# A change to a kernel

A Trainium2 kernel in raw Bass. Each change is traced through the code before it is run; then its result is given, and at the end why.

## The inputs

From the reference program:

~~~python
kernel_name = 'mk_conv_preact_d4_conv_nhwc128_r2_ac10bd'
~~~

The reference program's inputs, by name, type and shape:

~~~text
x: float32 [1, 192, 192, 64]
L0_conv_norm_w: float32 [64]
L0_conv_norm_b: float32 [64]
L0_conv_left_w: float32 [64, 64]
L0_conv_left_b: float32 [64]
L0_conv_right_w: float32 [64, 64]
L0_conv_right_b: float32 [64]
L0_conv_lgate_w: float32 [64, 64]
L0_conv_lgate_b: float32 [64]
L0_conv_rgate_w: float32 [64, 64]
L0_conv_rgate_b: float32 [64]
L0_conv_ogate_w: float32 [64, 64]
L0_conv_ogate_b: float32 [64]
L0_conv_ton_w: float32 [64]
L0_conv_ton_b: float32 [64]
L0_conv_out_w: float32 [64, 64]
L0_conv_out_b: float32 [64]
L1_conv_ln1_g: float32 [64]
L1_conv_ln1_b: float32 [64]
L1_conv_W_proj: float32 [64, 256]
L1_conv_W_gate: float32 [64, 64]
L1_conv_ln2_g: float32 [64]
L1_conv_ln2_b: float32 [64]
L1_conv_W_ab: float32 [64, 64]
L2_conv_ln_w: float32 [64]
L2_conv_ln_b: float32 [64]
L2_conv_w1: float32 [512, 64]
L2_conv_w2: float32 [64, 256]
L3_conv_mask: float32 [1, 192, 192]
L3_conv_norm_g: float32 [64]
L3_conv_norm_b: float32 [64]
L3_conv_norm_out_g: float32 [64]
L3_conv_norm_out_b: float32 [64]
L3_conv_Wa: float32 [64, 64]
L3_conv_ba: float32 [64]
L3_conv_Wb: float32 [64, 64]
L3_conv_bb: float32 [64]
L3_conv_Wga: float32 [64, 64]
L3_conv_bga: float32 [64]
L3_conv_Wgb: float32 [64, 64]
L3_conv_bgb: float32 [64]
L3_conv_Wo: float32 [64, 64]
L3_conv_bo: float32 [64]
L3_conv_Wgo: float32 [64, 64]
L3_conv_bgo: float32 [64]
~~~

## The kernel

This version passes the check below. Parts that the changes do not touch are left out, as marked.

~~~python
from contextlib import ExitStack
import numpy as np
import concourse.bass as bass
from concourse import mybir
F32 = mybir.dt.float32
BF16 = mybir.dt.bfloat16
ALU = mybir.AluOpType
ACT = mybir.ActivationFunctionType
AX = mybir.AxisListType
P = 128
N = 192
C = 64
U = 8
ROW = U * C
TILES = N * N // (P * U)
# ... lines 16 to 19 left out
GPQ = GROUPS // QUARTERS
GN_COUNT = float(N * N * 2)
GN_EPS = 1e-5
LN_EPS = 1e-5
ROOT_C = 8.0
PAIRS = U // 2
# ... lines 26 to 28 left out
PROJ = 5 * C
BLK = 8
# ... lines 31 to 33 left out
HID = 256
FP8_MAX = 448.0
SPLIT = float(2 ** 20)
SUBNORMAL = 1.5 * 2.0 ** 14
TRIANGLES = {0: 0, 1: 1, 3: 2}
LAST = 3
FIRST = 2
RING = 4
WHOLE = [(0, 1), (1, 6), (6, 12), (12, 18), (18, 24), (24, 30), (30, 36)]
SUM_PARTS = [(0, 4), (4, 8), (8, 12), (12, 16), (16, 36)]
X_LOADS, RES_LOADS, X_STORES = (1, 2, 1, 1), (2, 3, 0, 2), (2, 1, 1, 1)
DVE_TOKENS = {(0, 0): 3, (0, 1): 2, (1, 0): 3, (1, 1): 2, (2, 0): 1, (3, 0): 2, (3, 1): 2}
def pipeline(eng, stages, n=TILES, t0=0):
    leads = [stage[0] for stage in stages]
    turn = RING if any(len(stage) > 2 for stage in stages) else 2
    first, start, end = t0 - max(leads), t0 + 2 - min(leads), t0 + n - min(leads)
    turns = 0
    def step(i, buffer, which):
        for lead, f, *ring in stages:
            if which(lead):
                t, m = i(lead), buffer + lead
                f(t, m % 2, m % RING) if ring else f(t, m % 2)
    def peeled(i):
        step(lambda lead: i + lead, i, lambda lead: t0 <= i + lead < t0 + n)
    for i in range(first, start):
        peeled(i)
    if turns:
        with eng.Fori(start, start + turn * (turns - 1) + 1, turn) as i:
            for j in range(turn):
                step(lambda lead: i + (j + lead), start + j, lambda lead: True)
    for i in range(start + turn * turns, end):
        peeled(i)
def wait_free(eng, semaphore, value):
    if not (isinstance(value, int) and value <= 0):
        eng.wait_ge(semaphore, value)
def build(nc, x_in, weights, biases, norms, mask, mlp_norm, w1, w2, out, layers=4):
    with ExitStack() as ctx:
        def sb(name, shape, dt=F32):
            return ctx.enter_context(nc.sbuf_tensor(name, shape, dt))
        def sem(name):
            return ctx.enter_context(nc.semaphore(name))
# ... lines 75 to 78 left out
        work = sb("work", [P, 11264])
        def part(buf, lo, n, bufs=2):
            return buf[:, lo:lo + n * bufs].rearrange("p (b f) -> p b f", b=bufs)
        xin, _, _, xn, xnT = (part(work, 1024 * k, ROW) for k in range(5))
        normed = part(work, 1024, ROW, RING)
        sig = part(work, 6144, U * 3 * C)
        wbias = work[:, 9216:9216 + 3 * (PROJ + C)].rearrange("p (q e) -> p q e", q=3)
        w_out = work[:, 10368:10368 + 2 * C]
        b_rows = work[:, 0:B_SLOTS * BLK * N].rearrange("p (b s k n) -> p b s k n", b=B_SLOTS, s=2, k=BLK // 2)
        xres, gate = part(work, 0, ROW, RING), part(work, 8192, ROW, RING)
        xn_out = part(work, 2048, ROW, RING)
        xnew, shifted, squares = (part(work, 5120 + 1024 * k, ROW) for k in range(3))
# ... lines 91 to 97 stand in the diff
        scaled = part(wide, 8192, U * HID)
        magic = part(wide, 12288, U * HID // 2).bitcast(BF16)
        relu_a = part(wide, 16384, 2 * HID)
# ... lines 101 to 106 stand in the diff
        fold_tmp = wide[:, 24576:24576 + PROJ + C]
        ident = sb("ident", [P, P])
# ... lines 109 to 114 stand in the diff
        mlp_wb = sb("mlp_wb", [P, 2, C])
        mask_sb = sb("mask_sb", [P, COLS])
        mask_t = sb("mask_t", [P, 2, U])
        stats = sb("stats", [P, 2, PAIRS, 6])
        ln_s = sb("ln_s", [P, 2, 3, U])
        VAR, RSTD, SHIFT = range(3)
# ... lines 121 to 126 stand in the diff
        anchor = sb("anchor", [P, C])
        gn_mean = sb("gn_mean", [P, C])
        gn_rstd = sb("gn_rstd", [P, C])
        gn_s = sb("gn_s", [P, 8, GROUPS])
        gn_roots = sb("gn_roots", [P, GROUPS])
        w1s = sb("w1s", [P, 3, 2 * HID], BF16)
        w2s = sb("w2s", [P, 3, 2 * C], BF16)
        ps = ctx.enter_context(nc.psum_tensor("ps", [P, 8, 512], F32))
# ... lines 135 to 140 stand in the diff
         s_quant, s_quant_abs, s_quant_pe, s_wscale,
         x_loaded,
         x_centred,
         x_scaled,
         ln_step,
# ... lines 146 to 166 left out
         sq_ready,
         sums_ready,
         input_acc, input_summed,
# ... lines 170 to 183 stand in the diff
        res_loaded = [res_loaded] + [sem(f"sem_res_{k}") for k in range(1, RING)]
        x_whole = [sem(f"sem_whole_{k}") for k in range(len(WHOLE))]
# ... lines 186 to 195 stand in the diff
            return (n - b) * (each // 2) + each
        def tile_landed(dmas, l, t, b, ring=2):
            each = 16 * dmas[l]
            return (t - b) * (each // ring) + (each + all_landed(dmas, l, ring))
        def all_landed(dmas, l, ring=2):
            return TILES // ring * 16 * sum(dmas[:l])
        def tokens(ap):
            return ap.rearrange("p (u c) -> p u c", c=C)
        def over_tokens(ap):
            return ap.unsqueeze(1).to_broadcast([P, U, C])
        def over_channels(ap):
            return ap.unsqueeze(2).to_broadcast([P, U, C])
# ... lines 208 to 219 left out
        def _(sp):
# ... lines 221 to 254 left out
            sp.dma_start(x_all[:, 0, :], x_in[0]).then_inc(x_whole[0], 16)
            sp.dma_start(wfold[:], weights).then_inc(s_params, 16)
            sp.dma_start(nrm[:], norms).then_inc(s_params, 16)
            sp.dma_start(wbias, biases.partition_broadcast(P)).then_inc(s_params, 16)
            sp.dma_start(mlp_wb[:], mlp_norm.partition_broadcast(P)).then_inc(s_params, 16)
            sp.dma_start(mask_sb[:], mask).then_inc(s_params, 16)
            sp.wait_ge(s_const, 1)
            sp.dma_start(wq_raw[:, 0:512], w1).then_inc(s_params, 16)
            sp.dma_start(wq_raw[0:C, 512:768], w2).then_inc(s_params, 16)
# ... lines 264 to 270 stand in the diff
                wait_free(sp, xnew_ready, x_base(l) + t - 3)
                for dst, src in rows_of(xres[:, r, :], x_source(l, t, part_b)):
                    sp.dma_start(dst, src).then_inc(res_loaded[r], 16)
                sp.dma_start(gate[:, r, :], gate_dram[TILES * q + t]).then_inc(res_loaded[r], 16)
            def load_residual_mlp(l, t, b):
                wait_free(sp, xnew_ready, x_base(l) + t - 1)
                for dst, src in rows_of(xres_m[:, b, :], x_source(l, t, False)):
                    sp.dma_start(dst, src).then_inc(mres_loaded[b], 16)
            def transpose_q(t, b):
                sp.wait_ge(hq_ready, t + 1)
                sp.dma_start_transpose(q_all[:, t, :, :], q_in[:, b, :]).then_inc(qT_ready[b], 16)
# ... lines 282 to 316 left out
            for b in range(2):
                sp.wait_ge(xnew_stored[b], all_landed(X_STORES, layers))
                sp.wait_ge(gate_stored[b], 8 * TILES * tri_before[layers])
        @block.gpsimd
        def _(pool):
            pool.memset(wq_raw[:, 512:768], 0.0).then_inc(s_const, 1)
            pool.memset(ident[:], 0.0).then_inc(s_const, 1)
# ... lines 324 to 331 stand in the diff
            def shift(src, r, b):
                wait_free(pool, sums_ready, r - 1)
                pool.tensor_tensor(tokens(shifted[:, b, :]), tokens(src), over_tokens(anchor[:]), ALU.subtract)\
                    .then_inc(shift_ready, 1)
            def shift_input(t, b):
                pool.tensor_tensor(tokens(whole_tile(t)), tokens(whole_tile(t)), over_tokens(anchor[:]), ALU.subtract)\
                    .then_inc(shift_ready, 1)
            pool.wait_ge(anchor_ready, 1)
            for k, (lo, hi) in enumerate(WHOLE):
                pool.wait_ge(x_whole[k], 16)
                pipeline(pool, [(0, shift_input)], hi - lo, lo)
            def group_rstd(l):
                pool.wait_ge(gn_var, l + 1)
                pool.tensor_tensor(gn_s[:, 6, 0:GPQ], gn_s[:, 7, 0:GPQ], half_power[:, 0:GPQ], ALU.pow).then_inc(gn_pow, 1)
            def centre(l, t, b, r):
                if isinstance(t, int) and t < FIRST:
                    return
# ... lines 349 to 366 stand in the diff
                pool.tensor_tensor(ln_s[:, b, RSTD, :], ln_s[:, b, VAR, :], half_power[:, 0:U], ALU.pow)\
                    .then_inc(rstd_ready, 1)
            def update_mlp(l, t, b):
                pool.wait_ge(prod_ready, x_base(l) + t + 1)
                wait_free(pool, xnew_stored[b], tile_landed(X_STORES, l, t - 2, b))
                pool.tensor_tensor(xnew[:, b, :], prod_m[:, b, :], xres_m[:, b, :], ALU.add).then_inc(xnew_ready, 1)
# ... lines 373 to 384 stand in the diff
                                    (5, lambda t, b, r: centre(l, t, b, r), RING),
                                    (3, lambda t, b: token_rstd(l, 0, t, b))])
# ... lines 387 to 395 stand in the diff
        def _(dve):
            dve.wait_ge(anchor_sum, 1)
            dve.tensor_reduce(gn_s[:, 7, :], ps[:, 0, :].rearrange("p (u g e) -> p g u e", u=U, e=2), AX.XY, ALU.add)\
                .then_inc(anchor_step, 1)
            dve.wait_ge(anchor_step, 1)
            dve.tensor_scalar(anchor[:].rearrange("p (g e) -> p g e", e=2),
                              gn_s[:, 7, :].unsqueeze(2).to_broadcast([P, GROUPS, 2]),
                              1.0 / (P * U * 2), None, ALU.mult).then_inc(anchor_ready, 1)
# ... lines 404 to 409 left out
            chain(dve.tensor_reduce(wscale[:, 0, 0:4], w1_rows(wq_raw)[:, :, 0:C], AX.X, ALU.max,
                                    apply_absolute_value=True), 1)
            chain(dve.tensor_reduce(wscale[:, 0, 4:5], wq_raw[:, 512:768], AX.X, ALU.max,
                                    apply_absolute_value=True), 2)
# ... lines 414 to 459 left out
            def group_norm(l):
# ... lines 461 to 474 left out
                for k in range(QUARTERS):
                    last = dve.tensor_copy(gn_s[32 * k:32 * k + 32, 7, 0:GPQ], gn_s[32 * k:32 * k + 32, 5, GPQ * k:GPQ * (k + 1)])
                last.then_inc(gn_var, 1)
                step(dve.tensor_tensor(gn_mean[:].rearrange("p (g e) -> p g e", e=2), anchor[:].rearrange("p (g e) -> p g e", e=2),
                                       gn_s[:, 2, :].unsqueeze(2).to_broadcast([P, GROUPS, 2]), ALU.add), 6)
                if l in TRIANGLES:
                    for t in range(FIRST):
                        centre(l, t, t % 2, t)
                dve.wait_ge(gn_pow, l + 1)
                for k in range(QUARTERS):
                    last = dve.tensor_copy(gn_roots[32 * k:32 * k + 1, GPQ * k:GPQ * (k + 1)], gn_s[32 * k:32 * k + 1, 6, 0:GPQ])
                last.then_inc(gn_picked, 1)
# ... lines 487 to 496 stand in the diff
                if side == 0:
                    return lambda u: normed[:, r, u * C:(u + 1) * C]
                return lambda u: pairs[:, 0, :, bass.ds(t * U + u, 1)].rearrange("p c o -> p (c o)")
            def ln_pair(side, t, r, k):
                if side == 0:
                    return normed[:, r, 2 * k * C:(2 * k + 2) * C].rearrange("p (e c) -> p c e", e=2)
                return pairs[:, 0, :, bass.ds(t * U + 2 * k, 2)]
            def of_stats(b, what):
                return stats[:, b, :, :].rearrange("p k (e s) -> p (k e) s", s=3)[:, :, what]
            def output_weights(q):
# ... lines 507 to 510 left out
                for h in range(2):
                    rows = slice(C * h, C * h + C)
                    last = dve.tensor_copy(w_out[rows, C * h:C * h + C], wfold[rows, q, PROJ:PROJ + C])
# ... lines 514 to 536 stand in the diff
                    wait_free(dve, xnT_psum, tr_base(l, side) + t + 1 - dst.shape[1])
                for u in range(DVE_TOKENS[l, side]):
                    last = dve.tensor_scalar(dst[:, r % dst.shape[1], u * C:(u + 1) * C], src(u), small(b, RSTD)[:, u:u + 1],
                                             small(b, SHIFT)[:, u:u + 1], ALU.mult, ALU.add)
                last.then_inc(xn_ready, 1)
            def layer_norm(l, side, dst, lead, big=()):
                big = list(big)
                at = lambda f: lambda t, b: f(l, side, t, b)
                return [(lead + 1, lambda t, b, r: ln_moments(l, side, t, b, r), RING), (lead, at(ln_shift)),
                        (lead + 1, at(ln_var)), *big[:1],
                        (lead, lambda t, b, r: normalise(l, side, dst, t, b, r), RING), *big[1:]]
            def store_pair(l, pair, t, b):
# ... lines 549 to 558 left out
                if l == 3:
                    for u in range(2):
                        last = dve.scalar_tensor_tensor(
# ... lines 562 to 564 left out
                else:
                    last = dve.tensor_tensor(dst[:, :, bass.ds(t * U + u0, 2)].rearrange("p k u -> p u k"),
                                             ps[:, bank:bank + 2, 0:VALUES], gates[:, u0:u0 + 2, 0:2 * C], ALU.mult)
                last.then_inc(pair_stored, 1)
            def move_products(q, k):
                for j in range(1, CHANNEL_PAIRS, 2):
                    dve.wait_ge(chan_done, CHANNEL_PAIRS * (BLOCKS * q + k) + j + 1)
                    dve.tensor_copy(pairs[:, 0, k * BLK + 2 * j:k * BLK + 2 * j + 2, :], ps[:, 2 * j:2 * j + 2, 0:COLS]).then_inc(z_dve, 1)
            def gated(l, t, b, r):
                q = TRIANGLES[l]
                dve.wait_ge(out_ready, TILES * q + t + 1)
                dve.wait_ge(res_loaded[r], tile_landed(RES_LOADS, l, t, r, RING))
                dve.tensor_tensor(gate[:, r, :], ps[:, b, :], gate[:, r, :], ALU.mult).then_inc(prod_ready, 1)
            def update(l, t, b, r):
                dve.wait_ge(prod_ready, x_base(l) + t + 1)
                wait_free(dve, xnew_stored[b], tile_landed(X_STORES, l, t - 2, b))
# ... lines 581 to 607 stand in the diff
                                         op0=ALU.max, op1=ALU.add).then_inc(hadd_ready, 1)
            def h_round(t, b):
                dve.wait_ge(hadd_ready, t + 1)
                wait_free(dve, qT_ready[b], 16 * (t // 2))
                dve.scalar_tensor_tensor(out=q_in[:, b, :], in0=h_magic[:, b, :], scalar=SUBNORMAL, in1=h_added[:, b, :],
                                         op0=ALU.max, op1=ALU.subtract).then_inc(hq_ready, 1)
            def hidden_rows(r):
                return hidden[:, r, :].rearrange("p (u f) -> p u f", f=HID)
            def hidden_product(pp, t, b, r):
                if pp == 0:
                    wait_free(dve, hid_scaled, 2 * (t - 3))
                dve.wait_ge(relu_ready, PAIRS * t + pp + 1)
                bank = 2 * (pp % 2)
                dve.tensor_tensor(hidden_rows(r)[:, 2 * pp:2 * pp + 2, :], ps[:, bank:bank + 2, HID:2 * HID],
                                  relu_a[:, pp % 2, :].rearrange("p (u f) -> p u f", f=HID), ALU.mult).then_inc(acc_used, 1)
            def tile_row(ap, t):
                return ap[:, bass.ds(t, 1), :].rearrange("p o u -> p (o u)")
            def hidden_amax(t, b, r):
                dve.wait_ge(acc_used, PAIRS * (t + 1))
# ... lines 627 to 633 stand in the diff
                dve.wait_ge(hid_step, 5 * t + 2)
                dve.tensor_scalar(sg_all[:, t, :], tok[:, 5, :], 1e-12, 1.0 / FP8_MAX, ALU.max, ALU.mult).then_inc(hid_step, 1)
            def hidden_inverse(t, b):
                dve.wait_ge(hid_step, 5 * t + 3)
                dve.reciprocal(tok[:, 7, :], sg_all[:, t, :]).then_inc(hid_step, 1)
            def hidden_rescale(t, b):
                dve.wait_ge(hid_step, 5 * t + 4)
                wait_free(dve, hid_scaled, 2 * (t - 1))
                dve.tensor_tensor(rescale[:, b, :], tok[:, 7, :], sx2_all[:, t, :], ALU.mult).then_inc(hid_step, 1)
# ... lines 643 to 661 left out
            for l in range(layers):
                group_norm(l)
                dve.wait_ge(gn_ready, l + 1)
                if l in TRIANGLES:
# ... lines 666 to 675 left out
                    dve.wait_ge(pair_stored, PAIRS * TILES * (q + 1))
                    for k in range(BLOCKS):
                        move_products(q, k)
                    dve.wait_ge(z_act, CHANNEL_PAIRS // 2 * BLOCKS * (q + 1))
                    dve.wait_ge(z_dve, CHANNEL_PAIRS // 2 * BLOCKS * (q + 1))
# ... lines 681 to 693 stand in the diff
                    round_ = lambda half: (-3, lambda t, b: hidden_round(half, t, b))
                    add = lambda half: (-3, lambda t, b: hidden_add(half, t, b))
                    pipeline(dve, [pair(0), (-6, lambda t, b: mlp_update(l, t, b)),
                                   add(0), pair(1), (-1, hidden_amax, RING),
                                   pair(2), (-1, amax_of_product), round_(0), (-1, hidden_row_scale), add(1), (-1, hidden_inverse),
                                   pair(3), (-1, hidden_rescale), round_(1)])
        @block.scalar
        def _(act):
            def square(r, b):
                act.wait_ge(shift_ready, r + 1)
                wait_free(act, sums_ready, r - 1)
                act.activation(squares[:, b, :], shifted[:, b, :], ACT.Square).then_inc(sq_ready, 1)
            def apart():
                act.sem_inc(s_apart, 1)
            def square_input(t, b):
# ... lines 709 to 711 left out
                act.activation(squares[:, b, :], whole_tile(t), ACT.Square).then_inc(sq_ready, 1)
            for k, (lo, hi) in enumerate(SUM_PARTS):
                pipeline(act, [(0, square_input)], hi - lo, lo)
                if k == 0:
                    act.wait_ge(s_quant, 5)
                    act.activation(wq_magic, wq_y, ACT.Abs, scale=SPLIT).then_inc(s_quant_abs, 1)
            def evacuate_xnT(m, t, b, free_sem, free_value):
                act.wait_ge(xnT_psum, m + 1)
                if not (isinstance(t, int) and t < 2):
                    wait_free(act, free_sem, free_value)
# ... lines 722 to 728 stand in the diff
                    if side:
                        apart()
                first = DVE_TOKENS[l, side]
                middle = (first + U) // 2
                for u in range(first if 0 in halves else middle, U if 1 in halves else middle):
                    if side == 0:
                        src = normed[:, r, u * C:(u + 1) * C]
                    else:
                        src = pairs[:, 0, :, bass.ds(t * U + u, 1)].rearrange("p c o -> p (c o)")
                    last = act.activation(dst[:, r % dst.shape[1], u * C:(u + 1) * C], src, ACT.Identity,
                                          scale=ln_s[:, b, RSTD, u:u + 1], bias=ln_s[:, b, SHIFT, u:u + 1])
                if 1 in halves:
                    last.then_inc(xn_act, 1)
            def gates(q, pair, t, b):
                tile = TILES * q + t
                n = PAIRS * tile + pair
                if pair == 0:
                    wait_free(act, gate_stored[b], landed(16, tile - 2, b))
                    wait_free(act, pair_stored, PAIRS * (tile - 1))
                act.wait_ge(proj_ready, n + 1)
                bank = PAIR_BANKS[n % 3]
                act.activation(sig[:, b, 2 * GATES * pair:2 * GATES * (pair + 1)].rearrange("p (e g) -> p e g", e=2),
                               ps[:, bank:bank + 2, VALUES:PROJ], ACT.Sigmoid).then_inc(sig_ready, 1)
            def store_gate(q, t, b):
                act.wait_ge(sig_ready, PAIRS * (TILES * q + t + 1))
                act.dma_start(tokens(gate_dram[TILES * q + t]),
                             sig[:, b, :].rearrange("p (u g) -> p u g", u=U)[:, :, 2 * C:3 * C]).then_inc(gate_stored[b], 16)
            def move_products(q, k):
                for j in range(0, CHANNEL_PAIRS, 2):
                    act.wait_ge(chan_done, CHANNEL_PAIRS * (BLOCKS * q + k) + j + 1)
# ... lines 759 to 764 stand in the diff
                act.activation(h_magic[:, b, :], h_scaled[:, b, :], ACT.Abs, scale=SPLIT).then_inc(habs_ready, 1)
            def relu(pp, t, b):
                k = PAIRS * t + pp
# ... lines 768 to 770 left out
                act.activation(relu_a[:, pp % 2, :].rearrange("p (u f) -> p u f", f=HID),
                               ps[:, bank:bank + 2, 0:HID], ACT.Relu).then_inc(relu_ready, 1)
            def hidden_scale(half, t, b, r):
# ... lines 774 to 776 left out
                for u in range(HALF * half, HALF * half + HALF):
                    last = act.activation(scaled[:, b, u * HID:(u + 1) * HID], hidden[:, r, u * HID:(u + 1) * HID],
# ... lines 779 to 784 left out
            for l in range(layers):
                if l in TRIANGLES:
# ... lines 787 to 796 left out
                    act.wait_ge(pair_stored, PAIRS * TILES * (q + 1))
# ... lines 798 to 804 left out
                    tail = [] if l == LAST else [(-1, lambda t, b: square(sum_base(l) + t, b))]
                    act.wait_ge(z_dve, CHANNEL_PAIRS // 2 * BLOCKS * (q + 1))
                    act.wait_ge(z_act, CHANNEL_PAIRS // 2 * BLOCKS * (q + 1))
# ... lines 808 to 817 stand in the diff
                    pipeline(act, [pair(0), scale(0),
                                   pair(1), absolute(0),
                                   pair(2), scale(1),
# ... lines 821 to 827 stand in the diff
                pe.wait_ge(sq_ready, r + 1)
                first = isinstance(t, int) and t == 0
                end = isinstance(t, int) and t == TILES - 1
                for bank in which:
                    src = shifted if bank == SUM else squares
                    last = pe.matmul(ps[:, bank, :], ones[:], src[:, b, :], start=first, stop=end, skip_group_check=True)
                if SQ in which:
                    last.then_inc(sums_ready, 1)
            for k, (lo, hi) in enumerate(SUM_PARTS):
                pipeline(pe, [(0, lambda t, b: add_to_sums(t, t, b, (SQ,)))], hi - lo, lo)
                if 1 <= k <= 3:
                    pe.wait_ge(s_fold, 4 * (k - 1) + 2)
                    pe.matmul(ps[:, 1, 0:PROJ + C], ones[0:C, :], fold_tmp[0:C, :], start=True, stop=True).then_inc(s_fold_pe, 1)
                if k == 3:
# ... lines 842 to 844 left out
                    for j in range(2):
                        last = pe.transpose(ps[:, 3, j * C:(j + 1) * C], wq_y[0:C, 512 + j * P:512 + (j + 1) * P], ident[0:C, 0:C])
                    last.then_inc(s_quant_pe, 1)
            pe.wait_ge(input_acc, TILES - 1)
            pe.matmul(ps[:, SUM, :], ones[:], acc, start=True, stop=True, skip_group_check=True).then_inc(input_summed, 1)
            pe.wait_ge(s_fold, 13)
            pe.wait_ge(s_quant, 19)
# ... lines 852 to 859 stand in the diff
                last.then_inc(xnT_psum, 1)
            def project(l, pair, t, b):
                q = TRIANGLES[l]
                n = PAIRS * (TILES * q + t) + pair
                if pair == 0:
                    pe.wait_ge(xnT_ready, tr_base(l, 0) + t + 1)
                wait_free(pe, pair_stored, n - 2)
                for odd in range(2):
                    rows = slice(C * odd, C * odd + C)
                    last = pe.matmul(ps[:, PAIR_BANKS[n % 3] + odd, 0:PROJ], xnT[rows, b, pair * P:(pair + 1) * P],
                                     wfold[rows, q, 0:PROJ], start=True, stop=True)
                last.then_inc(proj_ready, 1)
            def multiply(q, k):
# ... lines 873 to 881 left out
                def half_rows(c):
                    rows = slice(64 * (c % 2), 64 * (c % 2) + 64)
                    return b_rows[rows, slot, 1, c // 2, :], b_rows[rows, slot, 0, c // 2, :]
                def main_first_rows(first):
                    for c in range(BLK):
                        if first:
                            bank_moved(c)
                        last = pe.matmul(ps[:, c, 0:N], pairs[:, 1, k * BLK + c, 0:P], pairs[:, 0, k * BLK + c, 0:N],
# ... lines 890 to 892 left out
                def main_last_rows(first):
                    for c in range(BLK):
# ... lines 895 to 897 left out
                        last = pe.matmul(ps[:, c, 0:N], stat[:, 0:P], mov, start=first, stop=not first, skip_group_check=True)
# ... lines 899 to 925 left out
            def project_out(l, t, b):
                q = TRIANGLES[l]
                pe.wait_ge(xnT_ready, tr_base(l, 1) + t + 1)
                wait_free(pe, prod_ready, x_base(l) + t - 1)
                for k in range(PAIRS):
# ... lines 931 to 936 stand in the diff
                        pe.wait_ge(qT_ready[parity], 8 * TILES)
                k = PAIRS * t + pp
                wait_free(pe, acc_used, k - 1)
                for part_, width in enumerate((2 * HID, HID, HID)):
                    for h in range(2):
                        rows = slice(C * h, C * h + C)
                        last = pe.matmul(ps[:, 2 * (pp % 2) + h, 0:width], q_all[rows, t, pp, :], w1s[rows, part_, 0:width],
                                         start=part_ == 0, stop=part_ == 2, skip_group_check=True)
                last.then_inc(acc_ready, 1)
            def mlp_out(l, half, t, b):
# ... lines 947 to 949 left out
                for u in range(HALF * half, HALF * half + HALF):
                    for part_ in range(3):
                        for chunk in range(2):
                            last = pe.matmul(ps[:, O_BANK, u * C:(u + 1) * C], q_hidT[:, b, 2 * u + chunk, :],
# ... lines 954 to 957 left out
            for l in range(layers):
                pe.wait_ge(gn_picked, l + 1)
                pe.matmul(ps[:, 0, 0:GROUPS], ones[:], gn_roots[:], start=True, stop=True).then_inc(gn_spread, 1)
                if l in TRIANGLES:
                    q = TRIANGLES[l]
                    pe.wait_ge(w_step, q + 2)
                    pipeline(pe, [(0, lambda t, b: project(l, 0, t, b)),
                                  (0, lambda t, b: project(l, 1, t, b)),
                                  (1, lambda t, b, r: transpose_xn(l, 0, t, b, r), RING),
# ... lines 967 to 969 left out
                        multiply(q, k)
                    tail = [] if l == LAST else [(-2, lambda t, b: add_to_sums(t, sum_base(l) + t, b))]
# ... lines 972 to 977 stand in the diff
                    pipeline(pe, [pair(0), sums(SUM), pair(1), out_half(0),
                                  pair(2), sums(SQ), pair(3), out_half(1)])
# ... lines 980 to 1022 left out
~~~

## The check

Each version is built for the chip and then run in the instruction-level simulator with its race detector on. The run must end, and the outputs must be finite and agree with the reference within bounds. A version can fail by a data race, a semaphore race, a deadlock, NaN or inf, wrong values, a read of memory that it has not written, or a refusal by the build. The simulator fills memory that was never written with NaN and refuses most reads of bytes that still belong to an earlier tile.

## Change 1, to the kernel above

~~~diff
--- before.py
+++ after.py
@@ -91,7 +91,7 @@
         acc = work[:, 6144:6144 + ROW]
         x_all = pairs[:].rearrange("p a c n -> p (a c n)")[:, 0:TILES * ROW].rearrange("p (t f) -> p t f", t=TILES)
         wide = pairs[:].rearrange("p a c n -> p (a c n)")
-        h_norm, h_pre, h_act, h_scaled, h_added = (part(wide, 1024 * k, ROW) for k in range(5))
+        h_scaled, h_added = (part(wide, 1024 * k, ROW) for k in range(2))
         h_magic = part(wide, 5120, ROW // 2).bitcast(BF16)
         q_in = part(wide, 6144, ROW // 2).bitcast(BF16)
         hidden = part(wide, 0, U * HID, RING)
@@ -101,6 +101,11 @@
         q_all = wide[:, 17408:17408 + TILES * ROW // 2].bitcast(BF16).rearrange("p (t k n) -> p t k n", t=TILES, k=PAIRS)
         q_hid = part(work, 0, U * HID // 2).bitcast(BF16)
         q_hidT = part(work, 2048, U * HID // 2).bitcast(BF16).rearrange("p b (k n) -> p b k n", n=P)
+        x_chan = part(work, 1024, ROW, RING)
+        sigma, sigma_row = (part(work, 3072 + 2 * P * k, P) for k in range(2))
+        w_centre, w_centre_scale = (work[:, 3584 + P * k:3584 + P * (k + 1)] for k in range(2))
+        w_bias = work[:, 3840:3840 + ROW]
+        gn_pair = work[:, 4352:4352 + 4 * C].rearrange("p (k e c) -> p k e c", k=2, e=2)
         xres_m, prod_m = part(work, 8192, ROW), part(wide, 17408 + TILES * ROW, ROW)
         wq_raw, wq_y, wq_magic, wq_added, wq_q = (wide[:, TILES * ROW + 768 * k:TILES * ROW + 768 * (k + 1)] for k in range(5))
         w_rest = wide[:, TILES * ROW + 768 * 5:TILES * ROW + 768 * 5 + 640]
@@ -109,6 +114,8 @@
         ident16 = sb("ident16", [P, P], BF16)
         ones = sb("ones", [P, P])
         half_power = sb("half_power", [P, U])
+        root_power = sb("root_power", [P, U])
+        gn_column = sb("gn_column", [P, 2])
         wfold = sb("wfold", [P, 3, PROJ + C])
         nrm = sb("nrm", [P, 3, 4])
         nrm_d = sb("nrm_d", [P, 3, 2])
@@ -121,6 +128,7 @@
         tok = sb("tok", [P, 8, U])
         sx_all = sb("sx_all", [P, TILES, U])
         sx2_all = sb("sx2_all", [P, TILES, U])
+        var_all = sb("var_all", [P, TILES, U])
         sg_all = sb("sg_all", [P, TILES, U])
         rescale = sb("rescale", [P, 2, U])
         wscale = sb("wscale", [P, 3, 5])
@@ -135,6 +143,7 @@
         T_BANK, SUM, SQ = 4, 6, 7
         PAIR_BANKS = (0, 2, 6)
         O_BANK = 5
+        CENTRED_BANK, H_BANK, SIGMA_BANK, COLUMN_BANK = 0, 2, 6, 7
         (s_const,
          s_params,
          s_fold, s_fold_pe,
@@ -170,14 +179,16 @@
          gn_step, gn_var, gn_pow,
          gn_picked, gn_spread, gn_ready,
          anchor_sum, anchor_step, anchor_ready,
-         hw_ready, h_ready, h_step,
+         h_weights, gn_doubled, column_spread, column_ready,
+         x_turned, x_chan_ready, centred_ready, h_moments_ready, h_var_ready, sigma_ready, sigma_turned, sigma_row_ready,
+         g_ready, h_step, h_squared,
          hs_ready, habs_ready, hadd_ready, hq_ready,
          qT_ready, sx2_ready,
          acc_ready, relu_ready, acc_used,
          hid_step, hid_scaled, hid_abs, hid_added, hid_q,
          hqT_ready,
          mlp_out_ready, mres_loaded,
-         s_apart) = [sem(f"sem_{k}") for k in range(68)]
+         s_apart) = [sem(f"sem_{k}") for k in range(80)]
         x_loaded, gate_stored, xnew_stored, mres_loaded, qT_ready, hqT_ready = [
             (one, sem(f"sem_odd_{k}")) for k, one in enumerate((x_loaded, gate_stored, xnew_stored, mres_loaded, qT_ready, hqT_ready))]
         b_staged = [sem(f"sem_b_rows_{k}") for k in range(B_SLOTS)]
@@ -186,10 +197,10 @@
         tri_before = {l: sum(k in TRIANGLES for k in range(l)) for l in range(5)}
         def x_base(l):
             return TILES * l
+        def input_base(l):
+            return TILES * TRIANGLES[l]
         def sum_base(l):
             return TILES * (l + 1)
-        def ln_base(l, side):
-            return TILES * (l + tri_before[l] + side)
         def tr_base(l, side):
             return TILES * (2 * TRIANGLES[l] + side)
         def landed(each, n, b):
@@ -264,7 +275,10 @@
             for k, (lo, hi) in enumerate(WHOLE[1:]):
                 sp.dma_start(x_all[:, lo:hi, :], x_in[lo:hi].rearrange("t p f -> p t f")).then_inc(x_whole[k + 1], 16)
             def load_x(l, t, b, part_b):
-                wait_free(sp, x_centred, x_base(l) + t - 1)
+                if l in TRIANGLES:
+                    wait_free(sp, x_centred, input_base(l) + t - 1)
+                else:
+                    wait_free(sp, x_turned, t - 1)
                 for dst, src in rows_of(xin[:, b, :], x_source(l, t, part_b)):
                     sp.dma_start(dst, src).then_inc(x_loaded[b], 16)
             def load_residual(l, q, t, r, part_b):
@@ -324,8 +338,9 @@
             pool.memset(ident16[:], 0.0).then_inc(s_const, 1)
             pool.memset(ones[:], 1.0).then_inc(s_const, 1)
             pool.memset(half_power[:], -0.5).then_inc(s_const, 1)
+            pool.memset(root_power[:], 0.5).then_inc(s_const, 1)
             pool.memset(gn_roots[:], 0.0).then_inc(s_const, 1)
-            pool.wait_ge(s_const, 6)
+            pool.wait_ge(s_const, 7)
             for m in (ident, ident16):
                 pool.affine_select(out=m[:], in_=m[:], compare_op=ALU.not_equal, fill=1.0, base=0,
                                    pattern=[[-1, P]], channel_multiplier=1).then_inc(s_const, 1)
@@ -349,18 +364,18 @@
                 pool.wait_ge(x_loaded[b], tile_landed(X_LOADS, l, t, b))
                 if isinstance(t, int) and t == 0:
                     pool.wait_ge(gn_ready, l + 1)
-                wait_free(pool, xn_ready, ln_base(l, 0) + t - 3)
-                wait_free(pool, xn_act, ln_base(l, 0) + t - 3)
+                wait_free(pool, xn_ready, tr_base(l, 0) + t - 3)
+                wait_free(pool, xn_act, tr_base(l, 0) + t - 3)
                 pool.tensor_tensor(tokens(normed[:, r, :]), tokens(xin[:, b, :]), over_tokens(gn_mean[:]), ALU.subtract)\
                     .then_inc(x_centred, 1)
             def scale(l, t, b, r):
-                pool.wait_ge(x_centred, x_base(l) + t + 1)
+                pool.wait_ge(x_centred, input_base(l) + t + 1)
                 if isinstance(t, int) and t == 0:
                     pool.wait_ge(gn_ready, l + 1)
                 pool.tensor_tensor(tokens(normed[:, r, :]), tokens(normed[:, r, :]), over_tokens(gn_rstd[:]), ALU.mult)\
                     .then_inc(x_scaled, 1)
             def token_rstd(l, side, t, b):
-                n = ln_base(l, side) + t
+                n = tr_base(l, side) + t
                 pool.wait_ge(var_ready, n + 1)
                 wait_free(pool, xn_ready, n - 1)
                 wait_free(pool, xn_act, n - 1)
@@ -373,12 +388,26 @@
             def shift_new(l, t, b):
                 pool.wait_ge(xnew_ready, x_base(l) + t + 1)
                 shift(xnew[:, b, :], sum_base(l) + t, b)
-            def h_bias(t, b):
-                pool.wait_ge(hw_ready, t + 1)
-                wait_free(pool, hs_ready, t - 1)
-                pool.tensor_tensor(tokens(h_act[:, b, :]), tokens(h_pre[:, b, :]), over_tokens(mlp_wb[:, 1, :]), ALU.add)\
-                    .then_inc(h_ready, 1)
+            def mlp_weights():
+                pool.wait_ge(out_ready, 2 * TILES)
+                pool.memset(work[:, 3072:3072 + 2 * P], 0.0).then_inc(h_weights, 1)
+                pool.tensor_tensor(tokens(w_bias), over_tokens(mlp_wb[:, 1, :]), over_channels(ident[:, 0:U]), ALU.mult)                    .then_inc(h_weights, 1)
+                pool.memset(w_centre, 0.0).then_inc(h_weights, 1)
+                for e in range(2):
+                    rows = slice(C * e, C * e + C)
+                    pool.wait_ge(h_weights, 3 + e)
+                    pool.tensor_scalar(w_centre[rows, rows], ident[rows, rows], 1.0 / C, None, ALU.subtract).then_inc(h_weights, 1)
+                pool.wait_ge(h_weights, 5)
+                pool.tensor_tensor(w_centre_scale.rearrange("p (e c) -> p e c", e=2), w_centre.rearrange("p (e c) -> p e c", e=2),
+                                   mlp_wb[:, 0, :].unsqueeze(1).to_broadcast([P, 2, C]), ALU.mult).then_inc(h_weights, 1)
+            def h_sigma(t, b):
+                pool.wait_ge(h_var_ready, t + 1)
+                wait_free(pool, sigma_turned, t - 1)
+                wait_free(pool, h_step, 4 * (t - 2) + 2)
+                pool.tensor_tensor(sigma[:, b, 0:U], var_all[:, t, :], root_power[:], ALU.pow).then_inc(sigma_ready, 1)
             for l in range(layers):
+                if l not in TRIANGLES:
+                    mlp_weights()
                 group_rstd(l)
                 if l in TRIANGLES:
                     pipeline(pool, [(4, lambda t, b, r: scale(l, t, b, r), RING),
@@ -387,9 +416,7 @@
                     tail = [] if l == LAST else [(0, lambda t, b: shift_new(l, t, b))]
                     pipeline(pool, [(4, lambda t, b: token_rstd(l, 1, t, b))] + tail)
                 else:
-                    pipeline(pool, [(4, lambda t, b, r: scale(l, t, b, r), RING),
-                                    (3, lambda t, b: token_rstd(l, 0, t, b)),
-                                    (1, h_bias)])
+                    pipeline(pool, [(2, h_sigma)])
                     pipeline(pool, [(-6, lambda t, b: update_mlp(l, t, b)),
                                     (-6, lambda t, b: shift_new(l, t, b))])
         @block.vector
@@ -487,10 +514,16 @@
                 dve.wait_ge(gn_spread, l + 1)
                 dve.tensor_copy(gn_rstd[:].rearrange("p (g e) -> p g e", e=2),
                                 ps[:, 0, 0:GROUPS].unsqueeze(2).to_broadcast([P, GROUPS, 2])).then_inc(gn_ready, 1)
+                if l not in TRIANGLES:
+                    twice = lambda ap: ap.unsqueeze(1).to_broadcast([P, 2, C])
+                    dve.wait_ge(gn_ready, l + 1)
+                    dve.tensor_copy(gn_pair[:, 0, :, :], twice(gn_rstd[:])).then_inc(gn_doubled, 1)
+                    dve.scalar_tensor_tensor(out=gn_pair[:, 1, :, :], in0=twice(gn_mean[:]), scalar=-1.0, in1=twice(gn_rstd[:]),
+                                             op0=ALU.mult, op1=ALU.mult).then_inc(gn_doubled, 1)
+                    dve.wait_ge(column_spread, 1)
+                    dve.tensor_copy(gn_column[:], ps[:, COLUMN_BANK, 0:2]).then_inc(column_ready, 1)
             def centre(l, t, b, r):
                 dve.wait_ge(x_loaded[b], tile_landed(X_LOADS, l, t, b))
-                if l not in TRIANGLES:
-                    wait_free(dve, xn_act, ln_base(l, 0) + t - 3)
                 dve.tensor_tensor(tokens(normed[:, r, :]), tokens(xin[:, b, :]), over_tokens(gn_mean[:]), ALU.subtract)\
                     .then_inc(x_centred, 1)
             def ln_source(side, t, r):
@@ -514,23 +547,23 @@
                 last.then_inc(w_step, 1)
             def ln_moments(l, side, t, b, r):
                 if side == 0:
-                    dve.wait_ge(x_scaled, x_base(l) + t + 1)
+                    dve.wait_ge(x_scaled, input_base(l) + t + 1)
                 for k in range(PAIRS):
                     last = dve.bn_stats(stats[:, b, k, :], ln_pair(side, t, r, k))
                 last.then_inc(ln_step, 1)
             def small(b, k):
                 return ln_s[:, b, k, :]
             def ln_var(l, side, t, b):
-                dve.wait_ge(ln_step, ln_base(l, side) + t + 1)
+                dve.wait_ge(ln_step, tr_base(l, side) + t + 1)
                 dve.tensor_scalar(small(b, VAR), of_stats(b, 2), C * LN_EPS, None, ALU.add).then_inc(var_ready, 1)
             def ln_shift(l, side, t, b):
-                n = ln_base(l, side) + t
+                n = tr_base(l, side) + t
                 dve.wait_ge(rstd_ready, n + 1)
                 wait_free(dve, xn_act, n - 1)
                 dve.scalar_tensor_tensor(out=small(b, SHIFT), in0=of_stats(b, 1), scalar=-1.0, in1=small(b, RSTD),
                                          op0=ALU.mult, op1=ALU.mult).then_inc(shift_step, 1)
             def normalise(l, side, dst, t, b, r):
-                n = ln_base(l, side) + t
+                n = tr_base(l, side) + t
                 src = ln_source(side, t, r)
                 dve.wait_ge(shift_step, n + 1)
                 if l in TRIANGLES:
@@ -581,27 +614,39 @@
                 if l != LAST:
                     wait_free(dve, shift_ready, sum_base(l) + t - 1)
                 dve.tensor_tensor(xnew[:, b, :], gate[:, r, :], xres[:, r, :], ALU.add).then_inc(xnew_ready, 1)
-            def h_weight(t, b):
-                dve.wait_ge(xn_ready, ln_base(2, 0) + t + 1)
-                dve.wait_ge(xn_act, ln_base(2, 0) + t + 1)
-                wait_free(dve, h_ready, t - 1)
-                dve.tensor_tensor(tokens(h_pre[:, b, :]), tokens(h_norm[:, b, :]), over_tokens(mlp_wb[:, 0, :]), ALU.mult)\
-                    .then_inc(hw_ready, 1)
+            def h_moments(t, b):
+                dve.wait_ge(centred_ready, t + 1)
+                for k in range(PAIRS):
+                    last = dve.bn_stats(stats[:, b, k, :],
+                                        ps[:, CENTRED_BANK + b, 2 * k * C:(2 * k + 2) * C].rearrange("p (e c) -> p c e", e=2))
+                last.then_inc(h_moments_ready, 1)
+            def h_var(t, b):
+                dve.wait_ge(h_moments_ready, t + 1)
+                dve.tensor_scalar(var_all[:, t, :], of_stats(b, 2), C * LN_EPS, None, ALU.add).then_inc(h_var_ready, 1)
             def h_amax(t, b):
-                dve.wait_ge(h_ready, t + 1)
-                dve.tensor_reduce(tok[:, 0, :], tokens(h_act[:, b, :]), AX.X, ALU.max, apply_absolute_value=True)\
+                dve.wait_ge(g_ready, t + 1)
+                dve.tensor_reduce(tok[:, 0, :], tokens(ps[:, H_BANK + b, :]), AX.X, ALU.max, apply_absolute_value=True)\
                     .then_inc(h_step, 1)
+            def h_clip(t, b):
+                dve.wait_ge(h_step, 4 * t + 1)
+                dve.scalar_tensor_tensor(out=tok[:, 1, :], in0=sigma[:, b, 0:U], scalar=1e-12, in1=tok[:, 0, :],
+                                         op0=ALU.mult, op1=ALU.max).then_inc(h_step, 1)
             def h_scale(t, b):
-                dve.wait_ge(h_step, 3 * t + 1)
-                dve.tensor_scalar(tok[:, 1, :], tok[:, 0, :], 1e-12, 1.0 / FP8_MAX, ALU.max, ALU.mult).then_inc(h_step, 1)
+                dve.wait_ge(h_step, 4 * t + 2)
+                dve.tensor_scalar(sx_all[:, t, :], tok[:, 1, :], 1.0 / FP8_MAX, None, ALU.mult).then_inc(h_step, 1)
             def h_inverse(t, b):
-                dve.wait_ge(h_step, 3 * t + 2)
-                dve.tensor_copy(tile_row(sx_all, t), tok[:, 1, :])
-                dve.reciprocal(tok[:, 2, :], tok[:, 1, :]).then_inc(h_step, 1)
+                dve.wait_ge(h_step, 4 * t + 3)
+                dve.reciprocal(tok[:, 2, :], sx_all[:, t, :]).then_inc(h_step, 1)
             def h_rescale(t, b):
-                dve.wait_ge(h_step, 3 * t + 3)
-                dve.tensor_tensor(tokens(h_scaled[:, b, :]), tokens(h_act[:, b, :]), over_channels(tok[:, 2, :]), ALU.mult)\
+                dve.wait_ge(h_step, 4 * t + 4)
+                dve.tensor_tensor(tokens(h_scaled[:, b, :]), tokens(ps[:, H_BANK + b, :]), over_channels(tok[:, 2, :]), ALU.mult)\
                     .then_inc(hs_ready, 1)
+            def squares_of_scales():
+                dve.wait_ge(h_var_ready, TILES)
+                dve.reciprocal(var_all[:], var_all[:]).then_inc(sx2_ready, 1)
+                dve.wait_ge(sx2_ready, 1)
+                dve.wait_ge(h_squared, 1)
+                dve.tensor_tensor(sx2_all[:], sx2_all[:], var_all[:], ALU.mult).then_inc(sx2_ready, 1)
             def h_add(t, b):
                 dve.wait_ge(habs_ready, t + 1)
                 dve.scalar_tensor_tensor(out=h_added[:, b, :], in0=h_magic[:, b, :], scalar=SUBNORMAL, in1=h_scaled[:, b, :],
@@ -627,7 +672,7 @@
                 dve.tensor_reduce(tok[:, 3, :], hidden_rows(r), AX.X, ALU.max, apply_absolute_value=True).then_inc(hid_step, 1)
             def amax_of_product(t, b):
                 if t == 0:
-                    dve.wait_ge(sx2_ready, 1)
+                    dve.wait_ge(sx2_ready, 2)
                 dve.wait_ge(hid_step, 5 * t + 1)
                 dve.tensor_tensor(tok[:, 5, :], tok[:, 3, :], sx2_all[:, t, :], ALU.mult).then_inc(hid_step, 1)
             def hidden_row_scale(t, b):
@@ -681,13 +726,10 @@
                     pipeline(dve, layer_norm(l, 1, xn_out, 3, [(0, lambda t, b, r: gated(l, t, b, r), RING),
                                                                 (0, lambda t, b, r: update(l, t, b, r), RING)]))
                 else:
-                    pipeline(dve, layer_norm(l, 0, h_norm, 2, [(0, h_amax), (0, h_scale)]) + [
-                                   (1, h_weight),
-                                   (0, h_inverse),
-                                   (-1, h_add),
-                                   (0, h_rescale),
-                                   (-1, h_round),
-                                   (5, lambda t, b, r: centre(l, t, b, r), RING)])
+                    pipeline(dve, [(0, h_amax), (2, h_moments),
+                                   (0, h_clip), (2, h_var),
+                                   (0, h_scale), (-1, h_add), (0, h_inverse), (-1, h_round), (0, h_rescale)])
+                    squares_of_scales()
                     for b in range(2):
                         dve.wait_ge(qT_ready[b], 8 * TILES)
                     pair = lambda pp: (0, lambda t, b, r: hidden_product(pp, t, b, r), RING)
@@ -722,7 +764,7 @@
                 act.activation(xnT[:, b, :], ps[:, T_BANK + b, :], ACT.Copy, bias=1.0 / ROOT_C).then_inc(xnT_ready, 1)
             HALF_ONE, HALF_TWO, BOTH = (0,), (1,), (0, 1)
             def normalise(l, side, dst, dst_used, t, b, r, halves=BOTH):
-                n = ln_base(l, side) + t
+                n = tr_base(l, side) + t
                 if 0 in halves:
                     act.wait_ge(shift_step, n + 1)
                     dst_used(t)
@@ -759,6 +801,17 @@
                     apart()
                     act.activation(pairs[:, 0, k * BLK + 2 * j:k * BLK + 2 * j + 2, :], ps[:, 2 * j:2 * j + 2, 0:COLS], ACT.Copy)\
                         .then_inc(z_act, 1)
+            def evacuate_channels(t, b, r):
+                if t == 0:
+                    act.wait_ge(column_ready, 1)
+                act.wait_ge(x_turned, t + 1)
+                wait_free(act, g_ready, t - 3)
+                act.activation(x_chan[:, r, :], ps[:, T_BANK + b, :], ACT.Identity, scale=gn_column[:, 0:1], bias=gn_column[:, 1:2])\
+                    .then_inc(x_chan_ready, 1)
+            def evacuate_sigma(t, b):
+                act.wait_ge(sigma_turned, t + 1)
+                wait_free(act, g_ready, t - 1)
+                act.activation(sigma_row[:, b, :], ps[:, SIGMA_BANK, 0:P], ACT.Copy).then_inc(sigma_row_ready, 1)
             def h_abs(t, b):
                 act.wait_ge(hs_ready, t + 1)
                 wait_free(act, hq_ready, t - 1)
@@ -808,10 +861,9 @@
                     pipeline(act, [(1, lambda t, b: evacuate_xnT(tr_base(l, 1) + t, t, b, out_ready, TILES * q + t - 1)),
                                    (3, lambda t, b, r: normalise(l, 1, xn_out, xn_transposed(1), t, b, r), RING)] + tail)
                 else:
-                    pipeline(act, [(2, lambda t, b, r: normalise(l, 0, h_norm, lambda t: wait_free(act, hw_ready, t - 1), t, b, r), RING),
-                                   (0, h_abs)])
-                    act.wait_ge(h_step, 3 * TILES)
-                    act.activation(sx2_all[:], sx_all[:], ACT.Square).then_inc(sx2_ready, 1)
+                    pipeline(act, [(-1, h_abs), (4, evacuate_channels, RING), (1, evacuate_sigma)])
+                    act.wait_ge(h_step, 4 * TILES)
+                    act.activation(sx2_all[:], sx_all[:], ACT.Square).then_inc(h_squared, 1)
                     pair = lambda pp: (0, lambda t, b: relu(pp, t, b))
                     scale = lambda half: (-2, lambda t, b, r: hidden_scale(half, t, b, r), RING)
                     absolute = lambda half: (-2, lambda t, b: hidden_abs(half, t, b))
@@ -821,7 +873,7 @@
                                    pair(3), absolute(1), (-6, lambda t, b: square(sum_base(l) + t, b))])
         @block.tensor
         def _(pe):
-            pe.wait_ge(s_const, 8)
+            pe.wait_ge(s_const, 9)
             pe.wait_ge(x_whole[0], 16)
             pe.matmul(ps[:, 0, :], ones[:], x_all[:, 0, :], start=True, stop=True).then_inc(anchor_sum, 1)
             def add_to_sums(t, r, b, which=(SUM, SQ)):
@@ -852,8 +904,8 @@
             def transpose_xn(l, side, t, b, r):
                 m = tr_base(l, side) + t
                 src = xn_out[:, r, :] if side else xn[:, b, :]
-                pe.wait_ge(xn_ready, ln_base(l, side) + t + 1)
-                pe.wait_ge(xn_act, ln_base(l, side) + t + 1)
+                pe.wait_ge(xn_ready, tr_base(l, side) + t + 1)
+                pe.wait_ge(xn_act, tr_base(l, side) + t + 1)
                 wait_free(pe, xnT_ready, m - 1)
                 for k in range(PAIRS):
                     last = pe.transpose(ps[:, T_BANK + b, k * P:(k + 1) * P], src[:, k * P:(k + 1) * P], ident[:])
@@ -931,6 +983,32 @@
                     last = pe.matmul(ps[:, b, k * P:(k + 1) * P], xnT[:, b, k * P:(k + 1) * P],
                                      w_out, start=True, stop=True)
                 last.then_inc(out_ready, 1)
+            def turn_x(t, b):
+                pe.wait_ge(x_loaded[b], tile_landed(X_LOADS, 2, t, b))
+                wait_free(pe, x_chan_ready, t - 1)
+                for k in range(PAIRS):
+                    last = pe.transpose(ps[:, T_BANK + b, k * P:(k + 1) * P], xin[:, b, k * P:(k + 1) * P], ident[:])
+                last.then_inc(x_turned, 1)
+            def centred(t, b, r):
+                pe.wait_ge(x_chan_ready, t + 1)
+                wait_free(pe, h_moments_ready, t - 1)
+                for k in range(PAIRS):
+                    last = pe.matmul(ps[:, CENTRED_BANK + b, k * P:(k + 1) * P], x_chan[:, r, k * P:(k + 1) * P], w_centre,
+                                     start=True, stop=True)
+                last.then_inc(centred_ready, 1)
+            def turn_sigma(t, b):
+                pe.wait_ge(sigma_ready, t + 1)
+                wait_free(pe, sigma_row_ready, t)
+                pe.transpose(ps[:, SIGMA_BANK, 0:P], sigma[:, b, :], ident[:]).then_inc(sigma_turned, 1)
+            def weighted(t, b, r):
+                wait_free(pe, hs_ready, t - 1)
+                for k in range(PAIRS):
+                    pe.matmul(ps[:, H_BANK + b, k * P:(k + 1) * P], x_chan[:, r, k * P:(k + 1) * P], w_centre_scale,
+                              start=k == 0, stop=False, skip_group_check=True)
+            def biased(t, b):
+                pe.wait_ge(sigma_row_ready, t + 1)
+                pe.matmul(ps[:, H_BANK + b, :], sigma_row[:, b, :], w_bias, start=False, stop=True, skip_group_check=True)\
+                    .then_inc(g_ready, 1)
             def hidden_layer(pp, t, b):
                 if t == 0 and pp == 0:
                     for parity in range(2):
@@ -972,6 +1050,13 @@
                     pipeline(pe, [(0, lambda t, b: project_out(l, t, b)),
                                   (1, lambda t, b, r: transpose_xn(l, 1, t, b, r), RING)] + tail)
                 else:
+                    pe.wait_ge(h_weights, 6)
+                    pe.wait_ge(gn_doubled, 2)
+                    for k in range(2):
+                        last = pe.matmul(ps[:, COLUMN_BANK, k:k + 1], gn_pair[:, k, :, :].rearrange("p e c -> p (e c)"), ident[:, 0:1],
+                                         start=True, stop=True)
+                    last.then_inc(column_spread, 1)
+                    pipeline(pe, [(4, turn_x), (3, centred, RING), (1, turn_sigma), (1, weighted, RING), (1, biased)])
                     pair = lambda pp: (0, lambda t, b: hidden_layer(pp, t, b))
                     out_half = lambda half: (-5, lambda t, b: mlp_out(l, half, t, b))
                     sums = lambda bank: (-7, lambda t, b: add_to_sums(t, sum_base(l) + t, b, (bank,)))
~~~

### Trace

1. Hunks in order.
- `h_norm, h_pre, h_act` go; `h_scaled, h_added` move to `wide` 0:1024 and 1024:2048.
- New `work` views: `x_chan` 1024:3072 (4 slots), `sigma` 3072:3328, `sigma_row` 3328:3584, `w_centre` 3584:3712, `w_centre_scale` 3712:3840, `w_bias` 3840:4352, `gn_pair` 4352:4608.
- New tensors `root_power`, `gn_column`, `var_all`.
- Banks: centred 0/1, H 2/3, sigma 6, column 7.
- Semaphore list grows to `range(80)`.
- `input_base` added, `ln_base` replaced by `tr_base`.
- `load_x` waits on `x_turned` in layer 2.
- One more `s_const` increment; waits 6→7, 8→9.
- Pool: rebased waits, `mlp_weights`, `h_sigma`.
- DVE: `gn_pair`, `gn_column`, `h_moments`, `h_var`, four `h_step` steps, `squares_of_scales`, `sx2_ready` 2.
- ACT: `evacuate_channels`, `evacuate_sigma`, `h_squared`.
- PE: `turn_x`, `centred`, `turn_sigma`, `weighted`, `biased`, column matmuls.

2. Semaphore count. Removed: `hw_ready, h_ready, h_step` (3). Added: 4 + 8 + 3 = 15. 68 − 3 + 15 = 80, matching `range(80)`.

3. `s_const`. Seven memsets, wait 7, two `affine_select`: 9, which PE waits for.

4. Rebased counters. TILES = 36. Layer 2 no longer increments `ln_step`, `var_ready`, `rstd_ready`, `shift_step`, `xn_ready`, `xn_act`, `x_scaled`. `tr_base` gives 0, 36, 72, 108 for layers 0 and 1, and 144, 180 for layer 3; `input_base(3)` = 72. `centre` in `group_norm` is under `if l in TRIANGLES`, and the layer-2 `centre` stage is removed, so `x_centred` stands at 72 on entering layer 3. The counts are contiguous.

5. Are the `work` regions free when `mlp_weights` writes them? 3072:4352 overlaps `xn_out` (2048:4096) and `xnT` (4096:5120). `pool.wait_ge(out_ready, 2 * TILES)` follows layer 1's last `project_out`, which follows the last `transpose_xn` through `xnT_ready`; `out_ready` is indexed `TILES * q + t + 1`, so 72 is its value after q = 1. `gn_pair` in `xnT` is written by DVE after `gated` waited on the same value. Both are ordered.

6. Inside `mlp_weights`. The memsets and the `w_bias` write are disjoint. `wait_ge(h_weights, 3)` needs all three increments issued so far; e = 1 waits 4, then 5, and PE waits 6. `rows` for e = 1 starts at partition 64 on input and output, a legal quadrant. The first memset covers 3072:3328, both `sigma` buffers, so columns 8:128 are zero before `turn_sigma` transposes them. Does `h_sigma` race that memset? The wait for 3 lies between them on Pool.

7. Column matmuls. `gn_pair[:, k]` is [128, 128] with equal rows; times `ident[:, 0:1]` it puts channel m % 64's value on partition m, matching `turn_x`'s (token parity, channel) layout. Both matmuls use `start=True` in bank 7; the Trainium skill, "PSUM — Partial Sum Buffer", says that flag clears bits and leaves data, so column 0 survives. Bank 7 is `SQ`; its DVE readers stand earlier in `group_norm`, before `gn_var`, `gn_picked` and `gn_doubled`.

8. PE order per step i: `turn_x(i+4)`, `centred(i+3)`, `turn_sigma(i+1)`, `weighted(i+1)`, `biased(i+1)`.
- `turn_x(t)` into bank 4+b waits `x_chan_ready ≥ t−1`: tile t−2 evacuated.
- `centred(t)` into bank b waits `h_moments_ready ≥ t−1`. `centred(0)` against the DVE copy of `gn_rstd` from bank 0: `gn_doubled` 2 follows `gn_ready`.
- `turn_sigma(t)` waits `sigma_row_ready ≥ t`, so bank 6 was copied out.
- `weighted(t)` has no `x_chan_ready` wait, but `centred(t)` waited for t+1 two steps earlier on PE. `hs_ready ≥ t−1` frees bank 2+b; `h_amax(t−2)` precedes that through `h_step`.
- `evacuate_channels(t)` waits `g_ready ≥ t−3`: `biased(t−4)` complete. The Trainium skill, "TensorE: Matmul & The Clock Gate", states that matmuls complete in program order, which covers `weighted(t−4)` and `centred(t−4)`, the readers of slot r.

9. Accumulation in bank 2+b. `start=k == 0` clears the bits of the whole bank; k = 1..3 overwrite their columns and set the bits; `biased` adds over all 512 columns. `sigma_row` row u holds σ of token u; `w_bias` row u holds the bias in token u's columns and is zero from row 8. The sum is centred·w + σ·bias.

10. Deadlock? Take PE step i = 9. `turn_x(13)` needs `evacuate_channels(11)`, ACT step 7, needing `g_ready ≥ 8`, done at PE step 6. `centred(12)` needs `evacuate_channels(12)` at ACT step 8, behind `h_abs(7)`, needing `h_rescale(7)` at DVE step 7, needing `g_ready ≥ 8`; met. It also needs `h_moments(10)`, DVE step 8, behind `h_amax(8)`, `g_ready ≥ 9`, PE step 7. `turn_sigma(10)` needs `h_sigma(10)`: `h_var(10)` at DVE step 8 and `h_step ≥ 34`, `h_clip(8)`, same step. `weighted(10)` needs `h_rescale(8)`; DVE step 8 passes `h_add(7)`, needing `h_abs(7)`, already met. `biased(10)` needs `evacuate_sigma(10)`, ACT step 9, behind `evacuate_channels(13)`, whose `turn_x(13)` opened this PE step. At the start, `h_sigma(1)` waits 4·(−1)+2 ≤ 0 and is skipped. At the end `h_step` reaches 144 = `4 * TILES`. No cycle appears.

11. DVE and ACT reuse. `h_clip(t)` reads `sigma` after `h_amax(t)` waited `g_ready ≥ t+1`, downstream of `sigma_ready`; `h_sigma(t+2)` waits `h_step ≥ 4t+2`. `h_moments(t+2)` overwrites `stats[:, b]` read by `h_var(t)` two steps earlier; is that read ordered? `g_ready ≥ t+1`, awaited just before in `h_amax(t)`, descends from `h_var_ready ≥ t+1`. `h_rescale(t)` overwrites `h_scaled[:, b]`: ACT's reader `h_abs(t−2)` is covered by `habs_ready ≥ t` in `h_add(t−1)`; DVE's reader `h_add(t−2)` by `hadd_ready ≥ t` in `h_round(t−1)`. `h_add(t)` against `h_round(t−2)` on `h_added`: `h_abs(t)` waited `hq_ready ≥ t−1`. Each new DVE instruction has at most one PSUM input. `squares_of_scales` overwrites `var_all` after `h_amax(35)` saw `g_ready` 36, downstream of the last `h_sigma`. `x_chan`'s first writes follow `column_ready`, hence all of layer 1's `update`. The second MLP phase reuses banks 0–3 behind `qT_ready`; its `q_hid`, `q_hidT` waits are left out.

12. Values. In the triangle path `half_power` of (M2 + C·eps) gives rstd/8, so a factor `ROOT_C` = 8 is needed somewhere. Is it in the MLP path? With σ' = sqrt(M2 + C·eps) = 8σ, g = centred·W + σ'·B, so g/σ' = (centred/σ')·W + B. The old code computed `h_norm`·`mlp_wb[0]` + `mlp_wb[1]` with `h_norm` = centred/σ' from the same `RSTD`. The two are equal term by term, whatever scaling `mlp_wb` carries. `h_clip` gives max(1e-12·σ', amax g) = σ'·max(1e-12, amax h), the quotient g/sx is unchanged, and `sx2_all`/`var_all` restores the old square. Any reader of `sx_all` outside the printed lines is not visible; the printed second phase uses `sx2_all` and `sg_all`. An additive group-norm shift is per channel and is applied by `gn_column` before centring, as before. Rounding differs slightly and may flip some fp8 roundings.

13. Weighing. No printed access is left unordered, the counters agree, and the arithmetic matches the old path. The riskiest new access is `weighted` reading `x_chan[:, r]` with no wait of its own, closed by `pe.wait_ge(x_chan_ready, t + 1)` in `centred` and, against overwrite, by `wait_free(act, g_ready, t - 3)`. Residual risk lies in rounding and the omitted lines. The forecast is a pass.

Verdict before the run: it passes the check (chance of passing: 72 in 100).

### Result

The version passed the check.

## Why change 1 passed

A near version failed with a data race:

~~~text
RaceCondition: Serialization hazard (Pool instruction with Q7 core 4 writing SBUF partitions 64-79 then Pool instruction with Q7 core 0 writing SBUF partitions 64-79): the earlier instruction is Pool instruction #409 and engine Pool is only synchronized with Pool instructions through #406 when the current instruction issues; two Q7 cores both reading, or both writing, the same 16 SBUF partitions at the same time can corrupt data and hang the Pool engine (seen on trn2 hardware). Make the Pool engine wait for the earlier instruction's completion before it issues the current one.
Earlier instruction:
[cut]
~~~

From that version to this one:

~~~diff
--- before.py
+++ after.py
@@ -392,11 +392,11 @@
                 pool.wait_ge(out_ready, 2 * TILES)
                 pool.memset(work[:, 3072:3072 + 2 * P], 0.0).then_inc(h_weights, 1)
+                pool.tensor_tensor(tokens(w_bias), over_tokens(mlp_wb[:, 1, :]), over_channels(ident[:, 0:U]), ALU.mult)                    .then_inc(h_weights, 1)
+                pool.memset(w_centre, 0.0).then_inc(h_weights, 1)
                 for e in range(2):
-                    rows, others = slice(C * e, C * e + C), slice(C - C * e, P - C * e)
-                    pool.memset(w_centre[rows, others], 0.0).then_inc(h_weights, 1)
+                    rows = slice(C * e, C * e + C)
+                    pool.wait_ge(h_weights, 3 + e)
                     pool.tensor_scalar(w_centre[rows, rows], ident[rows, rows], 1.0 / C, None, ALU.subtract).then_inc(h_weights, 1)
-                pool.tensor_tensor(tokens(w_bias), over_tokens(mlp_wb[:, 1, :]), over_channels(ident[:, 0:U]), ALU.mult)\
-                    .then_inc(h_weights, 1)
-                pool.wait_ge(h_weights, 6)
+                pool.wait_ge(h_weights, 5)
                 pool.tensor_tensor(w_centre_scale.rearrange("p (e c) -> p e c", e=2), w_centre.rearrange("p (e c) -> p e c", e=2),
                                    mlp_wb[:, 0, :].unsqueeze(1).to_broadcast([P, 2, C]), ALU.mult).then_inc(h_weights, 1)
@@ -1051,5 +1051,5 @@
                                   (1, lambda t, b, r: transpose_xn(l, 1, t, b, r), RING)] + tail)
                 else:
-                    pe.wait_ge(h_weights, 7)
+                    pe.wait_ge(h_weights, 6)
                     pe.wait_ge(gn_doubled, 2)
                     for k in range(2):
~~~

The weakest place is `mlp_weights`, where Pool mixes full-height writes with writes that start at partition 64. The rule is a settled fact that the message applies: Q7 cores are counted from the operand's start partition, so partitions 64-79 belong to core 4 at start 0 and to core 0 at start 64. The message states that two cores both reading, or both writing, the same 16 partitions at once can corrupt data and hang Pool; it names partitions only, not columns. The Trainium skill, "GPSIMD Engine Reference", says consecutive Pool instructions are not a barrier between cores.

The near version had no wait between `pool.memset(work[:, 3072:3072 + 2 * P], 0.0)` (start 0) and the e = 1 writes to `w_centre[rows, others]` and `w_centre[rows, rows]` (start 64). That memset is likely #409, and the e = 1 memset likely the later instruction; the message is cut.

Here `pool.wait_ge(h_weights, 3 + e)` drains Pool: 3 covers the three full-height writes, 4 the e = 0 write, and `pool.wait_ge(h_weights, 5)` lets the start-64 write finish before the full-height `w_centre_scale` product. No chip run is shown (not run).

The trace in hindsight. Step 6 decided it: it counted `h_weights` waits 3, 4, 5 and PE's 6 correctly. It judged the e = 1 write only as "a legal quadrant" and the earlier writes as "disjoint", never naming the core-mapping hazard; disjoint columns do not protect against it, the waits do. Step 13 named `weighted` as riskiest, while the near failure lay in `mlp_weights`. Steps 7, 11 and 12 rested partly on left-out lines: the `SQ` readers in `group_norm`, the `q_hid` waits, and any other readers of `sx_all`. The pass settles those doubts and the fp8 rounding doubt for the simulator check only.

To carry over. When a change adds Pool compute instructions, adjacent or a few apart, whose operands start at different partitions but overlap in partition range, check for a wait on the earlier one's completion between them, even if their columns are disjoint.
